# A change to a kernel

A Trainium2 kernel in Tile for eight cores. Each change is traced through the code before it is run; then its result is given, and at the end why.

## The inputs

From the reference program:

~~~python
kernel_name = 'mk_cond_resid_d2_seqx_r8_57bb48'
~~~

The reference program's inputs, by name, type and shape, before any split over the cores:

~~~text
x: bfloat16 [128, 32, 128]
cond_8: bfloat16 [128, 8]
L0_cond_W_base: bfloat16 [128, 128]
L0_cond_b_base: bfloat16 [128]
L0_cond_As: bfloat16 [8, 16, 128]
L0_cond_Bs: bfloat16 [8, 128, 16]
L1_cond_skill_gate: bfloat16 [8, 128, 512]
L1_cond_skill_up: bfloat16 [8, 128, 512]
L1_cond_skill_down: bfloat16 [8, 512, 128]
L1_cond_shared_gate: bfloat16 [128, 512]
L1_cond_shared_up: bfloat16 [128, 512]
L1_cond_shared_down: bfloat16 [512, 128]
~~~

## The kernel

This version passes the check below.

~~~python
import ml_dtypes
import numpy as np
import concourse.bass as bass
import concourse.tile as tile
from concourse import mybir
from concourse.dve_ops import TENSOR_TENSOR_REDUCE
from concourse.masks import make_identity
BF = mybir.dt.bfloat16
F32 = mybir.dt.float32
I32 = mybir.dt.int32
U32 = mybir.dt.uint32
U16 = mybir.dt.uint16
ACT = mybir.ActivationFunctionType
ALU = mybir.AluOpType
AX = mybir.AxisListType
ET = mybir.EngineType
R8 = ("core_a", "core_b", "hbm")
NS = 129
def input_shard_spec():
    return {"x": (R8, None, None), "cond_8": (R8, None)}
def _table():
    t = np.zeros((16, 192), np.float32)
    for s in range(16):
        t[s, 0:128] = 8.0 * ((np.arange(128) % 16) == s)
        t[s, 128:144] = s < np.arange(16)
        t[s, 128 + s] = -100.0
        t[s, 144] = 2.0 * s
    t[:, 145:153] = np.arange(8)
    t[:, 153:161] = 16 * np.arange(8) + 100
    t[:, 161:177] = np.arange(16) - 100
    return t.astype(ml_dtypes.bfloat16)
def kernel(tc: tile.TileContext, ins: dict, outs: list) -> None:
    nc = tc.nc
    out = outs[0]
    x, cond = ins["x"], ins["cond_8"]
    table = nc.inline_tensor(_table(), name="route_table")
    with (
        tc.sbuf_pool(name="const", bufs=1) as cp,
        tc.sbuf_pool(name="wts", bufs=1) as wp,
        tc.sbuf_pool(name="act", bufs=1) as ap,
        tc.sbuf_pool(name="work", bufs=3) as kp,
        tc.psum_pool(name="pg", bufs=3) as pg,
        tc.psum_pool(name="pu", bufs=2) as pu,
        tc.psum_pool(name="py", bufs=1) as py,
        tc.manual_schedule(),
    ):
        xtok = ap.tile([128, 4, 128], BF, name="xtok")
        nc.sync.dma_start(out=xtok[:].rearrange("p j f -> p (j f)"),
                          in_=x[:, :, :].rearrange("s t f -> (s t f)").rearrange("(p f) -> p f", p=128))
        as_ = cp.tile([128, 128], BF, name="as_")
        nc.sync.dma_start(out=as_[:], in_=ins["L0_cond_As"][:, :, :].rearrange("e r c -> (e r) c"))
        cond16 = cp.tile([16, 8], BF, name="cond16")
        nc.scalar.dma_start(out=cond16[:], in_=cond[:, :])
        bs = cp.tile([128, 8, 16], BF, name="bs")
        nc.scalar.dma_start(out=bs[:], in_=ins["L0_cond_Bs"][:, :, :].rearrange("e o r -> o e r"))
        nc.scalar.preload_act_table(ACT.Gelu_apprx_tanh)
        ct = cp.tile([16, 192], BF, name="ct")
        nc.gpsimd.dma_start(out=ct[:], in_=table[:, :])
        ident = cp.tile([128, 128], BF, name="ident")
        make_identity(nc, ident[:])
        wb = cp.tile([128, 128], BF, name="wb")
        nc.gpsimd.dma_start(out=wb[:], in_=ins["L0_cond_W_base"][:, :])
        bb = cp.tile([128, 1], BF, name="bb")
        nc.gpsimd.dma_start(out=bb[:], in_=ins["L0_cond_b_base"][:].rearrange("(p o) -> p o", o=1))
        sg = wp.tile([128, 512], BF, name="sg")
        su = wp.tile([128, 512], BF, name="su")
        sd = wp.tile([128, 4, 128], BF, name="sd")
        WG = [wp.tile([128, 2, 512], BF, name=f"wg{j}") for j in range(4)]
        WU = [wp.tile([128, 2, 512], BF, name=f"wu{j}") for j in range(4)]
        WD = [wp.tile([128, 2, 4, 128], BF, name=f"wd{j}") for j in range(4)]
        def ldg(t, n, j):
            nc.sync.dma_start(out=t[j][:], in_=ins[n][2 * j:2 * j + 2].rearrange("e h i -> h e i"))
        def ldd(j):
            nc.sync.dma_start(out=WD[j][:].rearrange("p e c h -> p e (c h)"),
                              in_=ins["L1_cond_skill_down"][2 * j:2 * j + 2].rearrange("e (p c) h -> p e (c h)", c=4))
        nc.sync.dma_start(out=sg[:], in_=ins["L1_cond_shared_gate"][:, :])
        ldg(WG, "L1_cond_skill_gate", 0)
        nc.sync.dma_start(out=su[:], in_=ins["L1_cond_shared_up"][:, :])
        ldg(WU, "L1_cond_skill_up", 0)
        nc.sync.dma_start(out=sd[:], in_=ins["L1_cond_shared_down"][:, :].rearrange("(p c) h -> p c h", c=4))
        ldd(0)
        for j in range(1, 4):
            ldg(WG, "L1_cond_skill_gate", j)
            ldg(WU, "L1_cond_skill_up", j)
            ldd(j)
        zz = cp.tile([128, 512], BF, name="zz")
        nc.vector.memset(zz[:], 0.0)
        ones = cp.tile([16, 128], F32, name="ones")
        nc.vector.memset(ones[:], 1.0)
        oneb = cp.tile([16, 128], BF, name="oneb")
        nc.vector.memset(oneb[:], 1.0)
        xbuf = ap.tile([128, 3, 512], BF, name="xbuf")
        nc.gpsimd.memset(xbuf[:, 0, :].bitcast(F32), 0.0)
        nc.gpsimd.memset(xbuf[:, 2, :].bitcast(F32), 0.0)
        x1T = xbuf[:, 1, :]
        YP, YR, YE = 776 * 2, NS * 16, 520 * 2
        yall = ap.tile([128, YP + 2 * YR + YE], BF, name="yall")
        nc.vector.memset(yall[:, 0:YP].bitcast(F32), 0.0)
        nc.vector.memset(yall[:, YP + 2 * YR:].bitcast(F32), 0.0)
        nc.gpsimd.memset(yall[:, YP:YP + 2 * YR].bitcast(F32), 0.0)
        ybuf = [yall[:, YP + YR * h:YP + YR * h + YR] for h in range(2)]
        regs = {}
        for en, vs in ((nc.tensor, (1, 2, 4, 8, 32)), (nc.scalar, (1, 2, 4, 256)), (nc.vector, (1, 4, 16, 256))):
            regs[en.engine] = {v: en.to_reg(v) for v in vs}
        wm = pu.tile([128, 1024], F32, name="wm", tag="u")
        def warm(n, w=512):
            for i in range(n):
                nc.tensor.matmul(wm[:, 0:w], lhsT=zz[:, 0:128], rhs=zz[:, 0:w], start=True, stop=True)
        warm(4)
        cf = cp.tile([16, 8], F32, name="cf")
        nc.vector.tensor_copy(cf[:], cond16[:])
        crep = cp.tile([16, 8, 16], BF, name="crep")
        nc.vector.tensor_copy(crep[:], cond16[:].unsqueeze(2).to_broadcast([16, 8, 16]))
        m8 = cp.tile([16, 8], F32, name="m8")
        nc.vector.max(out=m8[:], in_=cf[:])
        ix = cp.tile([16, 8], U32, name="ix")
        nc.vector.max_index(out=ix[:], in_max=m8[:], in_values=cf[:])
        dd = cp.tile([16, 2], F32, name="dd")
        nc.vector.tensor_sub(dd[:, 0:1], m8[:, 0:1], m8[:, 1:2])
        nc.vector.tensor_sub(dd[:, 1:2], m8[:, 1:2], m8[:, 0:1])
        ixf = cp.tile([16, 2], F32, name="ixf")
        nc.vector.tensor_copy(ixf[:], ix[:, 0:2])
        tp = pg.tile([128, 4, 128], BF, name="tp", tag="g")
        for j in range(4):
            nc.tensor.transpose(tp[:, j, :], xtok[:, j, :], ident[:])
        pr = pg.tile([128, 512], F32, name="pr", tag="g")
        nc.tensor.matmul(pr[:, 16:32], lhsT=crep[:].rearrange("s e r -> s (e r)"), rhs=ident[0:16, 0:16], start=True, stop=True)
        tq = pg.tile([128, 3, 128], BF, name="tq", tag="g")
        l0w = cp.tile([128, 3, 128], BF, name="l0w")
        nc.tensor.transpose(tq[:, 0, :], as_[:], ident[:])
        nc.scalar.copy(l0w[:, 0, :], tq[:, 0, :])
        xT = ap.tile([128, 128, 4], BF, name="xT")
        nc.vector.tensor_copy(xT[:, 0:64, :].rearrange("p t j -> p j t"), tp[:, :, 0:64])
        nc.scalar.copy(xT[:, 64:128, :].rearrange("p t j -> p j t"), tp[:, :, 64:128])
        xTh = [xT[:, 64 * i:64 * i + 64, :].rearrange("p t j -> p (t j)") for i in range(2)]
        w2 = cp.tile([128, 16], F32, name="w2")
        nc.vector.tensor_scalar_mul(w2[:], pr[:, 16:32], 2.0)
        ph = pu.tile([128, 2, 512], F32, name="ph", tag="u")
        warm(1, 256)
        for i in range(2):
            nc.tensor.matmul(ph[:, 0, 256 * i:256 * i + 256], lhsT=l0w[:, 0, :], rhs=xTh[i], start=True, stop=True)
        nc.tensor.transpose(tq[:, 2, :], wb[:], ident[:])
        nc.tensor.transpose(tq[:, 1, :], bs[:].rearrange("o e r -> o (e r)"), ident[:])
        nc.scalar.copy(l0w[:, 1:3, :], tq[:, 1:3, :])
        mk = cp.tile([16, 2, 8], BF, name="mk")
        nc.vector.tensor_tensor(out=mk[:], in0=ct[:, 145:153].unsqueeze(1).to_broadcast([16, 2, 8]),
                                in1=ixf[:].unsqueeze(2).to_broadcast([16, 2, 8]), op=ALU.is_equal)
        mm = cp.tile([16, 8], BF, name="mm")
        nc.vector.tensor_add(mm[:], mk[:, 0, :], mk[:, 1, :])
        nc.tensor.matmul(pr[0:16, 0:8], lhsT=ct[:, 128:144], rhs=mm[:], start=True, stop=True)
        nc.tensor.matmul(pr[:, 8:16], lhsT=oneb[:], rhs=mm[:], start=True, stop=True)
        hts = ap.tile([128, 16, 32], BF, name="hts")
        for i in range(2):
            nc.vector.tensor_tensor(out=hts[:, 8 * i:8 * i + 8, :], in0=ph[:, 0, 256 * i:256 * i + 256].rearrange("p (s t) -> p s t", t=32),
                                    in1=w2[:, 8 * i:8 * i + 8].unsqueeze(2).to_broadcast([128, 8, 32]), op=ALU.mult)
        bbf = cp.tile([128, 1], F32, name="bbf")
        nc.scalar.copy(bbf[:], bb[:])
        oo = cp.tile([16, 8, 16], BF, name="oo")
        nc.vector.tensor_tensor(out=oo[:], in0=pr[0:16, 0:8].unsqueeze(2).to_broadcast([16, 8, 16]),
                                in1=ct[:, 161:177].unsqueeze(1).to_broadcast([16, 8, 16]), op=ALU.is_equal)
        cnt = cp.tile([1, 24], I32, name="cnt")
        nc.vector.tensor_scalar(out=cnt[:, 0:8], in0=pr[0:1, 8:16], scalar1=1.0, scalar2=None, op0=ALU.max)
        nc.vector.tensor_scalar(out=cnt[:, 8:16], in0=pr[0:1, 8:16], scalar1=1.0, scalar2=16.0, op0=ALU.max, op1=ALU.mult)
        nc.vector.tensor_scalar(out=cnt[:, 16:24], in0=pr[0:1, 8:16], scalar1=1.0, scalar2=64.0, op0=ALU.max, op1=ALU.mult)
        warm(2, 256)
        main0 = pg.tile([128, 256], F32, name="main0", tag="g")
        pi = py.tile([128, 512], F32, name="pi", tag="y")
        xl = cp.tile([16, 8], BF, name="xl")
        xi = cp.tile([128, 8], U16, name="xi")
        for i in range(2):
            o = main0[:] if i == 0 else ph[:, 1, 0:256]
            nc.tensor.matmul(o, lhsT=ident[:], rhs=xTh[i], start=True, stop=False)
            nc.tensor.matmul(o, lhsT=l0w[:, 2, :], rhs=xTh[i], start=False, stop=False)
            nc.tensor.matmul(o, lhsT=l0w[:, 1, :], rhs=hts[:, 8 * i:8 * i + 8, :].rearrange("p s t -> p (s t)"), start=False, stop=True)
            nc.scalar.activation(out=x1T[:, 256 * i:256 * i + 256], in_=o, func=ACT.Identity, bias=bbf[:], scale=1.0)
            if i == 0:
                for e in range(8):
                    nc.tensor.matmul(pi[0:16, 16 + e:17 + e], lhsT=oo[:, e, :], rhs=ct[:, 144:145], start=True, stop=True)
                nc.vector.tensor_copy(xl[:], pi[0:16, 16:24])
        nc.tensor.matmul(pi[:, 0:8], lhsT=ct[:, 0:128], rhs=xl[:], start=True, stop=True)
        nc.vector.tensor_copy(xi[:], pi[:, 0:8])
        th = cp.tile([16, 2], F32, name="th")
        nc.scalar.activation(out=th[:], in_=dd[:], func=ACT.Tanh, scale=0.5)
        xs = ap.tile([128, 8, 16, 32], BF, name="xs")
        for j in range(4):
            nc.gpsimd.indirect_copy(xs[:, 2 * j:2 * j + 2].rearrange("p e s t -> p (e s t)").bitcast(F32).rearrange("p (n t) -> p n t", t=16),
                                    x1T.bitcast(F32).rearrange("p (s t) -> p s t", t=16), xi[:, 2 * j:2 * j + 2], i_know_this_is_slow=True)
        def loads(eng_type, lo, hi):
            _, vals = nc.values_load_multi_w_load_instructions(
                cnt[0:1, lo:hi], engines=[eng_type], min_val=1, max_val=1024,
                skip_runtime_bounds_check_because="counts are clamped to 1..16 where they are computed")
            return vals
        pe_r, pe_o, ac_i, ac_o, dv_i, dv_o, dv_y, dv_w = [], [], [], [], [], [], [], []
        def pe_shapes():
            r = regs[ET.PE]
            pc = loads(ET.PE, 0, 16)
            for e in range(0, 8, 2):
                sr_ = [nc.tensor.shape_register(2 * e + i) for i in range(4)]
                one = (r[1], r[1])
                nc.tensor.move_shape(sr_, [sh for d in range(2) for sh in (
                    [(r[1], r[2]), (r[4], r[8]), (r[32], pc[e + d]), one], [(r[1], pc[8 + e + d]), one, one, one])])
                pe_r.extend([sr_[0], sr_[2]])
                pe_o.extend([sr_[1], sr_[3]])
        def act_shapes():
            r = regs[ET.Activation]
            acv = loads(ET.Activation, 8, 16)
            for e in range(0, 8, 2):
                sr_ = [nc.scalar.shape_register(2 * e + i) for i in range(4)]
                one = (r[1], r[1])
                nc.scalar.move_shape(sr_, [sh for d in range(2) for sh in (
                    [(r[1], acv[e + d]), (r[256], r[2]), one, one], [(r[4], acv[e + d]), (r[1], r[2]), one, one])])
                ac_i.extend([sr_[0], sr_[2]])
                ac_o.extend([sr_[1], sr_[3]])
        def dve_shapes():
            r = regs[ET.DVE]
            dvv = loads(ET.DVE, 0, 24)
            for e in range(8):
                rg = [nc.vector.shape_register(4 * e + i) for i in range(4)]
                one = (r[1], r[1])
                nc.vector.move_shape(rg, [[(r[256], r[4]), (r[1], dvv[8 + e]), one, one], [(r[1], dvv[16 + e]), one, one, one],
                                          [(r[1], dvv[8 + e]), one, one, one], [(0, r[16]), (r[1], dvv[e]), one, one]])
                dv_i.append(rg[0])
                dv_o.append(rg[1])
                dv_y.append(rg[2])
                dv_w.append(rg[3])
        hs = ap.tile([128, 4, 512], BF, name="hs")
        def shared_gu(cc):
            u = pu.tile([128, 2, 512], F32, name="u_s", tag="u")
            ge = kp.tile([128, 2, 512], BF, name="ge_s", tag="ge")
            for k in range(2):
                g = pg.tile([128, 512], F32, name="g_s", tag="g")
                nc.tensor.matmul(g[:], lhsT=sg[:, bass.ds(2 * cc + k, 128, step=4)], rhs=x1T, start=True, stop=True)
                nc.scalar.activation(out=ge[:, k, :], in_=g[:], func=ACT.Gelu_apprx_tanh)
            for k in range(2):
                nc.tensor.matmul(u[:, k, :], lhsT=su[:, bass.ds(2 * cc + k, 128, step=4)], rhs=x1T, start=True, stop=True)
            return u, ge
        def shared_mul(cc, u, ge):
            for k in range(2):
                nc.vector.tensor_tensor(out=hs[:, 2 * cc + k, :], in0=ge[:, k, :], in1=u[:, k, :], op=ALU.mult)
        us0, ge0 = shared_gu(0)
        wk = cp.tile([16, 2], F32, name="wk")
        nc.vector.tensor_scalar(out=wk[:], in0=th[:], scalar1=0.5, scalar2=0.5, op0=ALU.mult, op1=ALU.add)
        sr = cp.tile([16, 8], F32, name="sr")
        nc.vector.tensor_add(sr[:], pr[0:16, 0:8], ct[:, 153:161])
        pd = cp.tile([16, 2, 8], F32, name="pd")
        nc.vector.tensor_tensor(out=pd[:], in0=mk[:], in1=sr[:].unsqueeze(1).to_broadcast([16, 2, 8]), op=ALU.mult)
        sid = cp.tile([16, 2], F32, name="sid")
        nc.vector.reduce_sum(out=sid[:], in_=pd[:], axis=AX.X)
        sidb = cp.tile([16, 2], BF, name="sidb")
        nc.vector.tensor_copy(sidb[:], sid[:])
        pw = cp.tile([16, 2, 8], F32, name="pw")
        nc.vector.tensor_tensor(out=pw[:], in0=mk[:], in1=wk[:].unsqueeze(2).to_broadcast([16, 2, 8]), op=ALU.mult)
        we = cp.tile([16, 8], F32, name="we")
        nc.vector.tensor_add(we[:], pw[:, 0, :], pw[:, 1, :])
        wt = cp.tile([16, 8, 16], F32, name="wt")
        nc.vector.tensor_tensor(out=wt[:], in0=oo[:], in1=we[:].unsqueeze(2).to_broadcast([16, 8, 16]), op=ALU.mult)
        nc.tensor.matmul(pi[:, 8:10], lhsT=ct[:, 0:128], rhs=sidb[:], start=True, stop=True)
        nc.tensor.matmul(pi[:, 128:256], lhsT=ones[:], rhs=wt[:].rearrange("p a b -> p (a b)"), start=True, stop=True)
        ciA = cp.tile([128, 2], U16, name="ciA")
        nc.vector.tensor_scalar(out=ciA[:], in0=pi[:, 8:10], scalar1=768.0, scalar2=None, op0=ALU.min)
        ciB = cp.tile([128, 2], U16, name="ciB")
        nc.vector.tensor_scalar(out=ciB[:], in0=pi[:, 8:10], scalar1=-760.0, scalar2=0.0, op0=ALU.add, op1=ALU.max)
        ws = cp.tile([128, 128], F32, name="ws")
        nc.vector.tensor_copy(ws[:], pi[:, 128:256])
        shared_mul(0, us0, ge0)
        us1, ge1 = shared_gu(1)
        shared_mul(1, us1, ge1)
        pe_shapes()
        act_shapes()
        dve_shapes()
        x1v = x1T.rearrange("p (t h j) -> p h j t", h=2, j=2)
        hsv = hs[:].rearrange("p c (t h j) -> p c h j t", h=2, j=2)
        acc = py.tile([128, 2, 256], F32, name="acc", tag="y")
        base = ap.tile([128, 2, 256], F32, name="base")
        def base_mm():
            for h in range(2):
                for j in range(2):
                    nc.tensor.matmul(acc[:, h, 128 * j:128 * j + 128], lhsT=x1v[:, h, j], rhs=ident[:], start=(h == 0 and j == 0), stop=False, skip_group_check=True)
            for h in range(2):
                for j in range(2):
                    for c in range(4):
                        nc.tensor.matmul(acc[:, h, 128 * j:128 * j + 128], lhsT=hsv[:, c, h, j], rhs=sd[:, c, :], start=False, stop=(c == 3), skip_group_check=True)
            nc.scalar.copy(base[:], acc[:])
        units = [(e, h) for e in range(8) for h in range(2)]
        G, U, GE, HH, Y = {}, {}, {}, {}, {}
        def rhs(i):
            e, h = units[i]
            return xs[:, e].rearrange("p s (q h j) -> p h s q j", h=2, j=2)[:, h].shape_from_register(pe_r[e])
        def mm_g(i, cc):
            e, h = units[i]
            G[i, cc] = pg.tile([128, 2, 256], F32, name="g_e", tag="g")
            for k in range(2):
                nc.tensor.matmul(G[i, cc][:, k, :].shape_from_register(pe_o[e]), lhsT=WG[e // 2][:, e % 2, bass.ds(2 * cc + k, 128, step=4)],
                                 rhs=rhs(i), start=True, stop=True)
        def mm_u(i):
            e, h = units[i]
            U[i] = pu.tile([128, 4, 256], F32, name="u_e", tag="u")
            for c in range(4):
                nc.tensor.matmul(U[i][:, c, :].shape_from_register(pe_o[e]), lhsT=WU[e // 2][:, e % 2, bass.ds(c, 128, step=4)],
                                 rhs=rhs(i), start=True, stop=True)
        def gelu(i):
            e, h = units[i]
            GE[i] = kp.tile([128, 256, 4], BF, name="ge_e", tag="ge")
            for cc in range(2):
                nc.scalar.activation(out=GE[i][:, :, 2 * cc:2 * cc + 2].rearrange("p f k -> p k f").shape_from_register(ac_o[e]),
                                     in_=G[i, cc][:].shape_from_register(ac_i[e]), func=ACT.Gelu_apprx_tanh)
        def mul(i):
            e, h = units[i]
            HH[i] = kp.tile([128, 4, 256], BF, name="hh", tag="hh")
            nc.vector.custom_op(TENSOR_TENSOR_REDUCE, out=HH[i][:].rearrange("p c f -> p f c").shape_from_register(dv_i[e]),
                                in0=U[i][:].rearrange("p c f -> p f c").shape_from_register(dv_i[e]),
                                in1=GE[i][:].rearrange("p f c -> p (f c)").shape_from_register(dv_o[e]), s0=0.0, s1=1.0)
        def mm_d(i):
            e, h = units[i]
            for c in range(4):
                nc.tensor.matmul(yps[:, h, :].shape_from_register(pe_o[e]), lhsT=WD[e // 2][:, e % 2, c, :],
                                 rhs=HH[i][:, c, :].shape_from_register(pe_o[e]), start=(c == 0), stop=(c == 3))
        def yev(i):
            e, h = units[i]
            o = 16 * (16 * e + (1 if e >= 6 else 0))
            nc.vector.custom_op(TENSOR_TENSOR_REDUCE, out=ybuf[h][:, o:o + 256].shape_from_register(dv_y[e]),
                                in0=ws[:, 16 * e:16 * e + 16].unsqueeze(2).to_broadcast([128, 16, 16]).shape_from_register(dv_w[e]),
                                in1=yps[:, h, :].shape_from_register(dv_y[e]), s0=0.0, s1=1.0)
        yg = [ap.tile([128, 2, 32, 16], BF, name=f"yg{h}") for h in range(2)]
        def ygather(h, b):
            sl = ybuf[h][:, 1536 * b:1552 + 512 * b]
            nc.gpsimd.indirect_copy(yg[h][:, b].rearrange("p n t -> p (n t)").bitcast(F32).rearrange("p (n t) -> p n t", t=8),
                                    sl.bitcast(F32).rearrange("p (s t) -> p s t", t=8), (ciB if b else ciA)[:], i_know_this_is_slow=True)
        def combine(fin, h, b):
            v = yg[h][:, b].rearrange("p (k s) (q j) -> p k j (s q)", k=2, j=2)
            for j in range(2):
                for k in range(2):
                    nc.tensor.matmul(fin[:, 128 * j:128 * j + 128], lhsT=v[:, k, j], rhs=ident[:], start=(b == 0 and j == 0 and k == 0),
                                     stop=(b == 1 and k == 1), skip_group_check=True)
        n = len(units)
        mm_g(0, 0)
        mm_g(0, 1)
        base_mm()
        yps = py.tile([128, 2, 256], F32, name="yps", tag="y")
        mm_u(0)
        fin = {}
        for i in range(n):
            gelu(i)
            mul(i)
            if i > 0:
                yev(i - 1)
            if i + 1 < n:
                mm_g(i + 1, 0)
                mm_u(i + 1)
                mm_g(i + 1, 1)
            mm_d(i)
            if 12 <= i < 14:
                ygather(i - 12, 0)
        yev(n - 1)
        osb = ap.tile([128, 2, 256], BF, name="osb")
        every = [ap.tile([128, 8, 256], BF, name=f"every{h}") for h in range(2)]
        fin = [pg.tile([128, 512], F32, name=f"fin{h}", tag="g") for h in range(2)]
        for h in range(2):
            combine(fin[h], h, 0)
        for h in range(2):
            ygather(h, 1)
            combine(fin[h], h, 1)
            nc.vector.tensor_tensor(out=osb[:, h, :], in0=fin[h][:, 0:256], in1=base[:, h, :], op=ALU.add)
        with tc.collective(replica_groups=[list(range(8))], shared_outs=[every[0][:], every[1][:]], sems=2) as cc:
            for h in range(2):
                cc.remote_dma_broadcast_einops(every[h][:], osb[:, h, :], remote_sem=cc.sems[h], repeat="R p f -> S p R f")
            for h in range(2):
                cc.wait_inc(cc.sems[h], 16, acquire=[every[h][:]])
        ov = out[:, :, :].rearrange("b t f -> (b t f)").rearrange("(r p h f) -> h p r f", r=8, p=128, h=2)
        for h in range(2):
            nc.sync.dma_start(out=ov[h], in_=every[h][:])
~~~

## The check

Each version is built for the chip and then run in the instruction-level simulator with its race detector on. The run must end, and the outputs must be finite and agree with the reference within bounds. A version can fail by a data race, a semaphore race, a deadlock, NaN or inf, wrong values, a read of memory that it has not written, or a refusal by the build. The simulator fills memory that was never written with NaN and refuses most reads of bytes that still belong to an earlier tile. Tile gives a tile its slot at its first write; tiles of one tag take their slots in the order in which the code first writes them, while other ready work may be reordered; a deadlock over slots is found when the kernel is built. The race detector takes semaphore waits and drains, with what follows from them, as order. Queue order serves between TensorE's matmuls and transposes, except in the row-tile case below; on another engine it does not order a compute instruction's write after an earlier compute instruction's read, whatever the distance. It also counts as data races, when nothing orders them, two engines on one PSUM bank and 32-partition quadrant, reads included; two matmuls from different row tiles of one tiling mode into one bank and quadrant; and two Pool instructions in which different Q7 cores both read or both write the same 16 partitions, the cores being counted from each operand's start partition. A wait on an engine's compute instruction covers its earlier compute instructions. Most reads of SBUF or PSUM bytes last written under another tensor's name are refused, padding included.

## Change 1, to the kernel above

~~~diff
--- before.py
+++ after.py
@@ -99,14 +99,15 @@
         nc.vector.memset(yall[:, YP + 2 * YR:].bitcast(F32), 0.0)
         nc.gpsimd.memset(yall[:, YP:YP + 2 * YR].bitcast(F32), 0.0)
         ybuf = [yall[:, YP + YR * h:YP + YR * h + YR] for h in range(2)]
-        regs = {}
-        for en, vs in ((nc.tensor, (1, 2, 4, 8, 32)), (nc.scalar, (1, 2, 4, 256)), (nc.vector, (1, 4, 16, 256))):
-            regs[en.engine] = {v: en.to_reg(v) for v in vs}
         wm = pu.tile([128, 1024], F32, name="wm", tag="u")
         def warm(n, w=512):
             for i in range(n):
                 nc.tensor.matmul(wm[:, 0:w], lhsT=zz[:, 0:128], rhs=zz[:, 0:w], start=True, stop=True)
         warm(4)
+        warm(1, 256)
+        regs = {}
+        for en, vs in ((nc.tensor, (1, 2, 4, 8, 32)), (nc.scalar, (1, 2, 4, 256)), (nc.vector, (1, 4, 16, 256))):
+            regs[en.engine] = {v: en.to_reg(v) for v in vs}
         cf = cp.tile([16, 8], F32, name="cf")
         nc.vector.tensor_copy(cf[:], cond16[:])
         crep = cp.tile([16, 8, 16], BF, name="crep")
@@ -135,13 +136,15 @@
         xTh = [xT[:, 64 * i:64 * i + 64, :].rearrange("p t j -> p (t j)") for i in range(2)]
         w2 = cp.tile([128, 16], F32, name="w2")
         nc.vector.tensor_scalar_mul(w2[:], pr[:, 16:32], 2.0)
-        ph = pu.tile([128, 2, 512], F32, name="ph", tag="u")
-        warm(1, 256)
+        ph = [pu.tile([128, 1024], F32, name="ph0", tag="u"), pg.tile([128, 256], F32, name="ph1", tag="g")]
+        warm(2, 256)
         for i in range(2):
-            nc.tensor.matmul(ph[:, 0, 256 * i:256 * i + 256], lhsT=l0w[:, 0, :], rhs=xTh[i], start=True, stop=True)
+            nc.tensor.matmul(ph[i][:, 0:256], lhsT=l0w[:, 0, :], rhs=xTh[i], start=True, stop=True)
         nc.tensor.transpose(tq[:, 2, :], wb[:], ident[:])
         nc.tensor.transpose(tq[:, 1, :], bs[:].rearrange("o e r -> o (e r)"), ident[:])
         nc.scalar.copy(l0w[:, 1:3, :], tq[:, 1:3, :])
+        th = cp.tile([16, 2], F32, name="th")
+        nc.scalar.activation(out=th[:], in_=dd[:], func=ACT.Tanh, scale=0.5)
         mk = cp.tile([16, 2, 8], BF, name="mk")
         nc.vector.tensor_tensor(out=mk[:], in0=ct[:, 145:153].unsqueeze(1).to_broadcast([16, 2, 8]),
                                 in1=ixf[:].unsqueeze(2).to_broadcast([16, 2, 8]), op=ALU.is_equal)
@@ -150,25 +153,41 @@
         nc.tensor.matmul(pr[0:16, 0:8], lhsT=ct[:, 128:144], rhs=mm[:], start=True, stop=True)
         nc.tensor.matmul(pr[:, 8:16], lhsT=oneb[:], rhs=mm[:], start=True, stop=True)
         hts = ap.tile([128, 16, 32], BF, name="hts")
-        for i in range(2):
-            nc.vector.tensor_tensor(out=hts[:, 8 * i:8 * i + 8, :], in0=ph[:, 0, 256 * i:256 * i + 256].rearrange("p (s t) -> p s t", t=32),
+        def hscale(i):
+            nc.vector.tensor_tensor(out=hts[:, 8 * i:8 * i + 8, :], in0=ph[i][:, 0:256].rearrange("p (s t) -> p s t", t=32),
                                     in1=w2[:, 8 * i:8 * i + 8].unsqueeze(2).to_broadcast([128, 8, 32]), op=ALU.mult)
+        hscale(0)
+        hscale(1)
         bbf = cp.tile([128, 1], F32, name="bbf")
         nc.scalar.copy(bbf[:], bb[:])
         oo = cp.tile([16, 8, 16], BF, name="oo")
         nc.vector.tensor_tensor(out=oo[:], in0=pr[0:16, 0:8].unsqueeze(2).to_broadcast([16, 8, 16]),
                                 in1=ct[:, 161:177].unsqueeze(1).to_broadcast([16, 8, 16]), op=ALU.is_equal)
+        wk = cp.tile([16, 2], F32, name="wk")
+        nc.vector.tensor_scalar(out=wk[:], in0=th[:], scalar1=0.5, scalar2=0.5, op0=ALU.mult, op1=ALU.add)
+        sr = cp.tile([16, 8], F32, name="sr")
+        nc.vector.tensor_add(sr[:], pr[0:16, 0:8], ct[:, 153:161])
         cnt = cp.tile([1, 24], I32, name="cnt")
         nc.vector.tensor_scalar(out=cnt[:, 0:8], in0=pr[0:1, 8:16], scalar1=1.0, scalar2=None, op0=ALU.max)
         nc.vector.tensor_scalar(out=cnt[:, 8:16], in0=pr[0:1, 8:16], scalar1=1.0, scalar2=16.0, op0=ALU.max, op1=ALU.mult)
         nc.vector.tensor_scalar(out=cnt[:, 16:24], in0=pr[0:1, 8:16], scalar1=1.0, scalar2=64.0, op0=ALU.max, op1=ALU.mult)
-        warm(2, 256)
+        pw = cp.tile([16, 2, 8], F32, name="pw")
+        nc.vector.tensor_tensor(out=pw[:], in0=mk[:], in1=wk[:].unsqueeze(2).to_broadcast([16, 2, 8]), op=ALU.mult)
+        pd = cp.tile([16, 2, 8], F32, name="pd")
+        nc.vector.tensor_tensor(out=pd[:], in0=mk[:], in1=sr[:].unsqueeze(1).to_broadcast([16, 2, 8]), op=ALU.mult)
+        we = cp.tile([16, 8], F32, name="we")
+        nc.vector.tensor_add(we[:], pw[:, 0, :], pw[:, 1, :])
+        sid = cp.tile([16, 2], BF, name="sid")
+        with nc.allow_low_precision(reason="slot ids are integers below 128: exact in bf16"):
+            nc.vector.tensor_reduce(out=sid[:], in_=pd[:], axis=AX.X, op=ALU.add)
+        wt = cp.tile([16, 8, 16], F32, name="wt")
+        warm(1, 256)
         main0 = pg.tile([128, 256], F32, name="main0", tag="g")
         pi = py.tile([128, 512], F32, name="pi", tag="y")
         xl = cp.tile([16, 8], BF, name="xl")
         xi = cp.tile([128, 8], U16, name="xi")
         for i in range(2):
-            o = main0[:] if i == 0 else ph[:, 1, 0:256]
+            o = main0[:] if i == 0 else ph[0][:, 512:768]
             nc.tensor.matmul(o, lhsT=ident[:], rhs=xTh[i], start=True, stop=False)
             nc.tensor.matmul(o, lhsT=l0w[:, 2, :], rhs=xTh[i], start=False, stop=False)
             nc.tensor.matmul(o, lhsT=l0w[:, 1, :], rhs=hts[:, 8 * i:8 * i + 8, :].rearrange("p s t -> p (s t)"), start=False, stop=True)
@@ -177,10 +196,17 @@
                 for e in range(8):
                     nc.tensor.matmul(pi[0:16, 16 + e:17 + e], lhsT=oo[:, e, :], rhs=ct[:, 144:145], start=True, stop=True)
                 nc.vector.tensor_copy(xl[:], pi[0:16, 16:24])
+                nc.vector.tensor_tensor(out=wt[:], in0=oo[:], in1=we[:].unsqueeze(2).to_broadcast([16, 8, 16]), op=ALU.mult)
         nc.tensor.matmul(pi[:, 0:8], lhsT=ct[:, 0:128], rhs=xl[:], start=True, stop=True)
+        nc.tensor.matmul(pi[:, 8:10], lhsT=ct[:, 0:128], rhs=sid[:], start=True, stop=True)
         nc.vector.tensor_copy(xi[:], pi[:, 0:8])
-        th = cp.tile([16, 2], F32, name="th")
-        nc.scalar.activation(out=th[:], in_=dd[:], func=ACT.Tanh, scale=0.5)
+        nc.tensor.matmul(pi[:, 128:256], lhsT=ones[:], rhs=wt[:].rearrange("p a b -> p (a b)"), start=True, stop=True)
+        ciA = cp.tile([128, 2], U16, name="ciA")
+        nc.vector.tensor_scalar(out=ciA[:], in0=pi[:, 8:10], scalar1=768.0, scalar2=None, op0=ALU.min)
+        ciB = cp.tile([128, 2], U16, name="ciB")
+        nc.vector.tensor_scalar(out=ciB[:], in0=pi[:, 8:10], scalar1=-760.0, scalar2=0.0, op0=ALU.add, op1=ALU.max)
+        ws = cp.tile([128, 128], F32, name="ws")
+        nc.vector.tensor_copy(ws[:], pi[:, 128:256])
         xs = ap.tile([128, 8, 16, 32], BF, name="xs")
         for j in range(4):
             nc.gpsimd.indirect_copy(xs[:, 2 * j:2 * j + 2].rearrange("p e s t -> p (e s t)").bitcast(F32).rearrange("p (n t) -> p n t", t=16),
@@ -224,55 +250,14 @@
                 dv_y.append(rg[2])
                 dv_w.append(rg[3])
         hs = ap.tile([128, 4, 512], BF, name="hs")
-        def shared_gu(cc):
-            u = pu.tile([128, 2, 512], F32, name="u_s", tag="u")
-            ge = kp.tile([128, 2, 512], BF, name="ge_s", tag="ge")
-            for k in range(2):
-                g = pg.tile([128, 512], F32, name="g_s", tag="g")
-                nc.tensor.matmul(g[:], lhsT=sg[:, bass.ds(2 * cc + k, 128, step=4)], rhs=x1T, start=True, stop=True)
-                nc.scalar.activation(out=ge[:, k, :], in_=g[:], func=ACT.Gelu_apprx_tanh)
-            for k in range(2):
-                nc.tensor.matmul(u[:, k, :], lhsT=su[:, bass.ds(2 * cc + k, 128, step=4)], rhs=x1T, start=True, stop=True)
-            return u, ge
-        def shared_mul(cc, u, ge):
-            for k in range(2):
-                nc.vector.tensor_tensor(out=hs[:, 2 * cc + k, :], in0=ge[:, k, :], in1=u[:, k, :], op=ALU.mult)
-        us0, ge0 = shared_gu(0)
-        wk = cp.tile([16, 2], F32, name="wk")
-        nc.vector.tensor_scalar(out=wk[:], in0=th[:], scalar1=0.5, scalar2=0.5, op0=ALU.mult, op1=ALU.add)
-        sr = cp.tile([16, 8], F32, name="sr")
-        nc.vector.tensor_add(sr[:], pr[0:16, 0:8], ct[:, 153:161])
-        pd = cp.tile([16, 2, 8], F32, name="pd")
-        nc.vector.tensor_tensor(out=pd[:], in0=mk[:], in1=sr[:].unsqueeze(1).to_broadcast([16, 2, 8]), op=ALU.mult)
-        sid = cp.tile([16, 2], F32, name="sid")
-        nc.vector.reduce_sum(out=sid[:], in_=pd[:], axis=AX.X)
-        sidb = cp.tile([16, 2], BF, name="sidb")
-        nc.vector.tensor_copy(sidb[:], sid[:])
-        pw = cp.tile([16, 2, 8], F32, name="pw")
-        nc.vector.tensor_tensor(out=pw[:], in0=mk[:], in1=wk[:].unsqueeze(2).to_broadcast([16, 2, 8]), op=ALU.mult)
-        we = cp.tile([16, 8], F32, name="we")
-        nc.vector.tensor_add(we[:], pw[:, 0, :], pw[:, 1, :])
-        wt = cp.tile([16, 8, 16], F32, name="wt")
-        nc.vector.tensor_tensor(out=wt[:], in0=oo[:], in1=we[:].unsqueeze(2).to_broadcast([16, 8, 16]), op=ALU.mult)
-        nc.tensor.matmul(pi[:, 8:10], lhsT=ct[:, 0:128], rhs=sidb[:], start=True, stop=True)
-        nc.tensor.matmul(pi[:, 128:256], lhsT=ones[:], rhs=wt[:].rearrange("p a b -> p (a b)"), start=True, stop=True)
-        ciA = cp.tile([128, 2], U16, name="ciA")
-        nc.vector.tensor_scalar(out=ciA[:], in0=pi[:, 8:10], scalar1=768.0, scalar2=None, op0=ALU.min)
-        ciB = cp.tile([128, 2], U16, name="ciB")
-        nc.vector.tensor_scalar(out=ciB[:], in0=pi[:, 8:10], scalar1=-760.0, scalar2=0.0, op0=ALU.add, op1=ALU.max)
-        ws = cp.tile([128, 128], F32, name="ws")
-        nc.vector.tensor_copy(ws[:], pi[:, 128:256])
-        shared_mul(0, us0, ge0)
-        us1, ge1 = shared_gu(1)
-        shared_mul(1, us1, ge1)
         pe_shapes()
         act_shapes()
         dve_shapes()
         x1v = x1T.rearrange("p (t h j) -> p h j t", h=2, j=2)
         hsv = hs[:].rearrange("p c (t h j) -> p c h j t", h=2, j=2)
-        acc = py.tile([128, 2, 256], F32, name="acc", tag="y")
         base = ap.tile([128, 2, 256], F32, name="base")
         def base_mm():
+            acc = pg.tile([128, 2, 256], F32, name="acc", tag="g")
             for h in range(2):
                 for j in range(2):
                     nc.tensor.matmul(acc[:, h, 128 * j:128 * j + 128], lhsT=x1v[:, h, j], rhs=ident[:], start=(h == 0 and j == 0), stop=False, skip_group_check=True)
@@ -280,8 +265,8 @@
                 for j in range(2):
                     for c in range(4):
                         nc.tensor.matmul(acc[:, h, 128 * j:128 * j + 128], lhsT=hsv[:, c, h, j], rhs=sd[:, c, :], start=False, stop=(c == 3), skip_group_check=True)
-            nc.scalar.copy(base[:], acc[:])
-        units = [(e, h) for e in range(8) for h in range(2)]
+            return acc
+        units = [("s", 0), ("s", 1)] + [(e, h) for e in range(8) for h in range(2)]
         G, U, GE, HH, Y = {}, {}, {}, {}, {}
         def rhs(i):
             e, h = units[i]
@@ -289,34 +274,53 @@
         def mm_g(i, cc):
             e, h = units[i]
             G[i, cc] = pg.tile([128, 2, 256], F32, name="g_e", tag="g")
+            if e == "s":
+                nc.tensor.matmul(G[i, cc][:].rearrange("p k f -> p (k f)"), lhsT=sg[:, bass.ds(2 * h + cc, 128, step=4)], rhs=x1T, start=True, stop=True)
+                return
             for k in range(2):
                 nc.tensor.matmul(G[i, cc][:, k, :].shape_from_register(pe_o[e]), lhsT=WG[e // 2][:, e % 2, bass.ds(2 * cc + k, 128, step=4)],
                                  rhs=rhs(i), start=True, stop=True)
         def mm_u(i):
             e, h = units[i]
             U[i] = pu.tile([128, 4, 256], F32, name="u_e", tag="u")
+            if e == "s":
+                for k in range(2):
+                    nc.tensor.matmul(U[i][:, 2 * k:2 * k + 2, :].rearrange("p k f -> p (k f)"), lhsT=su[:, bass.ds(2 * h + k, 128, step=4)], rhs=x1T, start=True, stop=True)
+                return
             for c in range(4):
                 nc.tensor.matmul(U[i][:, c, :].shape_from_register(pe_o[e]), lhsT=WU[e // 2][:, e % 2, bass.ds(c, 128, step=4)],
                                  rhs=rhs(i), start=True, stop=True)
-        def gelu(i):
-            e, h = units[i]
-            GE[i] = kp.tile([128, 256, 4], BF, name="ge_e", tag="ge")
-            for cc in range(2):
-                nc.scalar.activation(out=GE[i][:, :, 2 * cc:2 * cc + 2].rearrange("p f k -> p k f").shape_from_register(ac_o[e]),
-                                     in_=G[i, cc][:].shape_from_register(ac_i[e]), func=ACT.Gelu_apprx_tanh)
+        def gelu(i, cc):
+            e, h = units[i]
+            if cc == 0:
+                GE[i] = kp.tile([128, 256, 4], BF, name="ge_e", tag="ge")
+            if e == "s":
+                nc.scalar.activation(out=GE[i][:].rearrange("p f c -> p (f c)")[:, 512 * cc:512 * cc + 512],
+                                     in_=G[i, cc][:].rearrange("p k f -> p (k f)"), func=ACT.Gelu_apprx_tanh)
+                return
+            nc.scalar.activation(out=GE[i][:, :, 2 * cc:2 * cc + 2].rearrange("p f k -> p k f").shape_from_register(ac_o[e]),
+                                 in_=G[i, cc][:].shape_from_register(ac_i[e]), func=ACT.Gelu_apprx_tanh)
         def mul(i):
             e, h = units[i]
+            if e == "s":
+                nc.vector.tensor_tensor(out=hs[:, 2 * h:2 * h + 2, :].rearrange("p c f -> p (c f)"), in0=GE[i][:].rearrange("p f c -> p (f c)"),
+                                        in1=U[i][:].rearrange("p c f -> p (c f)"), op=ALU.mult)
+                return
             HH[i] = kp.tile([128, 4, 256], BF, name="hh", tag="hh")
             nc.vector.custom_op(TENSOR_TENSOR_REDUCE, out=HH[i][:].rearrange("p c f -> p f c").shape_from_register(dv_i[e]),
                                 in0=U[i][:].rearrange("p c f -> p f c").shape_from_register(dv_i[e]),
                                 in1=GE[i][:].rearrange("p f c -> p (f c)").shape_from_register(dv_o[e]), s0=0.0, s1=1.0)
         def mm_d(i):
             e, h = units[i]
+            if e == "s":
+                return
             for c in range(4):
                 nc.tensor.matmul(yps[:, h, :].shape_from_register(pe_o[e]), lhsT=WD[e // 2][:, e % 2, c, :],
                                  rhs=HH[i][:, c, :].shape_from_register(pe_o[e]), start=(c == 0), stop=(c == 3))
         def yev(i):
             e, h = units[i]
+            if e == "s":
+                return
             o = 16 * (16 * e + (1 if e >= 6 else 0))
             nc.vector.custom_op(TENSOR_TENSOR_REDUCE, out=ybuf[h][:, o:o + 256].shape_from_register(dv_y[e]),
                                 in0=ws[:, 16 * e:16 * e + 16].unsqueeze(2).to_broadcast([128, 16, 16]).shape_from_register(dv_w[e]),
@@ -335,22 +339,30 @@
         n = len(units)
         mm_g(0, 0)
         mm_g(0, 1)
-        base_mm()
+        mm_u(0)
+        mm_g(1, 0)
+        mm_u(1)
         yps = py.tile([128, 2, 256], F32, name="yps", tag="y")
-        mm_u(0)
-        fin = {}
         for i in range(n):
-            gelu(i)
+            for cc in range(2):
+                gelu(i, cc)
+            if i == 10:
+                nc.scalar.copy(base[:], acc[:])
             mul(i)
-            if i > 0:
-                yev(i - 1)
+            if i >= 2:
+                yev(i - 2)
             if i + 1 < n:
-                mm_g(i + 1, 0)
-                mm_u(i + 1)
                 mm_g(i + 1, 1)
+            if i + 2 < n:
+                mm_g(i + 2, 0)
+                mm_u(i + 2)
             mm_d(i)
-            if 12 <= i < 14:
-                ygather(i - 12, 0)
+            if i == 9:
+                acc = base_mm()
+            if units[i] == (6, 1):
+                ygather(0, 0)
+                ygather(1, 0)
+        yev(n - 2)
         yev(n - 1)
         osb = ap.tile([128, 2, 256], BF, name="osb")
         every = [ap.tile([128, 8, 256], BF, name=f"every{h}") for h in range(2)]
~~~

### Trace

1. Hunks in the diff's order.
 - `regs` moves below `warm(4)` and one `warm(1, 256)` into `wm` is added.
 - `ph` becomes a list: `ph0` (tag "u", two banks) and `ph1` (tag "g"); the warm-up there grows to 2; `th` moves up.
 - `hscale` reads `ph[i]`; `wk`, `sr`, `pw`, `pd`, `we` and `sid` move up; `sid` becomes a bf16 reduction and `sidb` goes.
 - `main0` stays; the second output is `ph[0][:, 512:768]`; `wt`, `ciA`, `ciB`, `ws` and their `pi` matmuls move ahead of the gathers.
 - `shared_gu` and `shared_mul` go; `acc` leaves tag "y" for tag "g" and is made inside `base_mm`.
 - `units` gains `("s",0)` and `("s",1)`, with branches in each stage; `gelu` takes `cc`.
 - The loop runs two units ahead for G(i,0) and U; `yev` lags by 2; `base_mm` runs at i=9, the copy at i=10, the first gathers at unit (6,1).

2. PSUM space. pg has 3 tiles of at most 2 KiB (3 banks), pu has 2 of 4 KiB (4 banks), py has 1. That is 8 of 8, unchanged by the diff, since `ph0` is 4 KiB and `ph1` and `acc` each fit one bank.

3. Tag "u". First writes run `wm`, `ph0`, U(0), U(1). The late `warm(1, 256)` still writes `wm`, which holds its own slot beside `ph0`. U(0) needs `wm` finished, and its last matmul is earlier in TensorE order. U(1) needs `ph0` finished; its last reader is the Identity activation with i=1, which depends only on earlier work. Does hscale(0) meet the second main matmul in a bank? `[:, 0:256]` is bank 0 of `ph0` and `[:, 512:768]` is bank 1, and that matmul also needs `hts`.

4. Tag "g" in the prologue. First writes run `tp`, `pr`, `tq`, `ph1`, `main0`. `ph1` takes the slot of `tp`, whose two readers are the `xT` copies that `ph1` needs anyway. At `main0`, `pr` has its last reads in `sr` and `cnt`, and `tq` in the `l0w[:, 1:3, :]` copy; all stand earlier in the code. G(0,0), G(0,1) and G(1,0) then use the free slot and those of `ph1` and `main0`, whose readers are hscale(1) and the activation.

5. Moved small values. `th` reads `dd`, written far above. `wk` reads `th`, now above it. `sr` reads `pr[0:16, 0:8]` after its matmul. `pw` needs `mk` and `wk`, `pd` needs `mk` and `sr`, and `wt` needs `oo` and `we`; each is defined and written first. Is the bf16 `sid` exact? Each row of `pd` has one nonzero, 16·e plus a rank, at most 127, and bf16 holds it; the sum adds zeros. `allow_low_precision` wraps the reduction, so that builder check is addressed. `lhsT=ct` and `rhs=sid` are both bf16 on 16 partitions.

6. `pi` bank. Three matmul outputs, columns 0:8, 8:10 and 128:256, each with start and stop, do not accumulate on one another, and by the Trainium skill's PSUM page a start clears bits, not data. `xi` is copied between the second and third; the third has to wait for this read of the same bank, which the bank-level tracking gives. VectorE issues `xl`, `wt`, `xi`, `ciA`, `ciB`, `ws`; the third matmul needs `wt`, which precedes `xi`, so no cycle forms. `yps` takes this slot at mm_d(2), after `ws`.

7. Shared units. G(0,cc) is 512 columns of chunk 2h+cc. GE flat columns 512·cc to 512·cc+512 hold it. U planes 2k and 2k+1 flatten to bank k, chunk 2h+k. `hs[:, 2h:2h+2, :]` flattens to 1024 in the same order. For h=1 the chunks are 2 and 3. `mul` has one PSUM input and one SBUF input, both starting at partition 0, which VectorE accepts. `mm_d` and `yev` return for "s", so `HH[0]` and `pe_o["s"]` are never looked up.

8. Loop by hand, G slots. Before i=0: G(0,0), G(0,1), G(1,0), all three slots. At i=0 the two gelus free two; G(1,1) and G(2,0) fill them. At i=8 the state ends as G(9,0), G(9,1), G(10,0). At i=9 gelu(9) frees two; G(10,1) and G(11,0) fill them. Then `base_mm` wants a fourth tile, `acc`, with three live. Is this a deadlock?

9. The slot that `acc` takes is G(10,0)'s, freed by gelu(10,0), which stands later in the code. TensorE stops at the first `base_mm` matmul. ScalarE's next item is gelu(10,0): its input was written at i=8, and GE(10) needs GE(7), freed by mul(7). mul(7) needs U(7), written at i=5. None of it waits on `acc`, so gelu(10,0) runs and `acc` gets its slot. G(10,1) also stands before `base_mm`, so gelu(10,1) runs too. The ScalarE copy to `base` then waits for `acc`, whose inputs `hs` and `x1T` are long done. G(11,1) takes the slot freed by gelu(10,1), and G(12,0) the one `acc` leaves after the copy. The wait graph has no cycle. A builder that placed everything in strict code order over all engines would stop here; the printed rule lets other ready work move ahead of a waiting first write. How `manual_schedule()` narrows that is not in the printed lines.

10. U slots. U(i+2) is first written at i, after mul(i) has read U(i); two are live. HH lives from mul(i) to mm_d(i), and three slots are enough.

11. `yps`. At i=4 the order is mul(4), yev(2) reading half 0, mm_d(4) writing half 0. mm_d(3) wrote half 1 at i=3 in the same bank, so yev(2) beside mm_d(3) would be a bank conflict if unordered. Both are accesses to one tensor and one bank by two engines, and Tile serializes such a pair whatever the columns. mm_d(4) starting clears the bits of half 1, but that group has stopped and its data stay for yev(3). Last trips: i=17 does yev(15) and mm_d(17); then yev(16) and yev(17) follow. All sixteen expert units are evacuated.

12. First gathers. Unit (6,1) is i=15. By then yev(13), unit (5,1), has been issued. `ygather(h, 0)` reads columns 0 to 1552; expert 5 ends at 1536, slot 96 holds the memset zeros, and expert 6 starts at 1552. yev(14) therefore touches nothing the gather reads, and both halves are complete. Index 768 over 8 words is slot 96, inside the slice.

13. `acc` accumulation. Only the first matmul starts, clearing the bank; the other column blocks overwrite and later ones add. One bank holds the whole tile, and `base` is written at i=10 before the final additions. The `fin` tiles come after all G are read, so two slots are free for them.

14. Weighing. Values, indices and first reads line up. The riskiest new access is the first write of `acc` at i=9 with three live G tiles; it is closed by `gelu(i, cc)` at i=10, which depends on nothing behind `base_mm`. The remaining doubt is a slot deadlock at build, possible only under strict code order over all engines. The forecast is a pass.

Verdict before the run: it passes the check (chance of passing: 76 in 100).

### Result

The version passed the check.

## Why change 1 passed

A near version deadlocked:

~~~text
concourse.bass_interp.DeadlockException: Deadlock detected!
Tile acc_647 (needed by I-648, InstMatmult from kernel.py::263) is waiting for a slot of tag 'g' of pool 'pg' (bufs=3); all of that tag's slots are held by g_e_614, g_e_632, g_e_635.
If the tiles on a line above must be live at the same time, raise bufs= for their tag or give some of them another tag.
Core 0, ins I-649, InstMatmult from kernel.py::263 deadlocked waiting for instruction I-648, InstMatmult from kernel.py::263 to start in instruction I-649
Core 0, ins I-650, InstMatmult from kernel.py::263 deadlocked waiting for instruction I-649, InstMatmult from kernel.py::263 to start in instruction I-650
[cut]
~~~

From that version to this one:

~~~diff
--- before.py
+++ after.py
@@ -266,5 +266,5 @@
                     for c in range(4):
                         nc.tensor.matmul(acc[:, h, 128 * j:128 * j + 128], lhsT=hsv[:, c, h, j], rhs=sd[:, c, :], start=False, stop=(c == 3), skip_group_check=True)
-            nc.scalar.copy(base[:], acc[:])
+            return acc
         units = [("s", 0), ("s", 1)] + [(e, h) for e in range(8) for h in range(2)]
         G, U, GE, HH, Y = {}, {}, {}, {}, {}
@@ -347,4 +347,6 @@
             for cc in range(2):
                 gelu(i, cc)
+            if i == 10:
+                nc.scalar.copy(base[:], acc[:])
             mul(i)
             if i >= 2:
@@ -357,5 +359,5 @@
             mm_d(i)
             if i == 9:
-                base_mm()
+                acc = base_mm()
             if units[i] == (6, 1):
                 ygather(0, 0)
~~~

The weak place is the first write of `acc`, now tag "g" in pool `pg` with `bufs=3`. At i = 9 three G tiles are live: G(10,0), G(10,1) and G(11,0). `acc` therefore needs a slot that only a gelu of unit 10 can free, and `gelu(i, cc)` for i = 10 stands after `base_mm()` in the code.

TensorE can stop there safely because ScalarE has no base work in front of those gelus: `base_mm` ends in `return acc`, and `nc.scalar.copy(base[:], acc[:])` is issued under `if i == 10:` after both gelus. Their G inputs were written before `acc`, so they run and free the slot; the matmuls follow, then the copy.

The near version had the copy inside `base_mm`, ahead of gelu(10,0) on ScalarE. Copy waited for `acc`, `acc` for a slot, and the slot for a gelu behind the copy. Its message says `acc_647` waits for tag 'g' with all slots held by `g_e_614`, `g_e_632`, `g_e_635`, likely those three tiles. That a tile gets its slot at its first write is stated under the check, and that all three slots were held is in the message. The quoted part of the message shows no ScalarE instruction, but the two versions differ only in where the copy to `base` is issued, and that alone turned the deadlock into a pass; this bears out that the copy held up the gelus behind it.

On a chip. No chip run of this version is shown, and a pass in the simulator leaves that open.

The trace in hindsight. The forecast was right. Step 9 decided it: "ScalarE's next item is gelu(10,0)". Step 14 credits `gelu(i, cc)` and omits the position of the copy after it, the line the near version lacked.

Step 5 is false in "Each row of pd has one nonzero": expert 0 with rank 0 gives 16·0 + 0 = 0, so at most one; the exactness up to 127 stands. Step 6 is false in "Three matmul outputs": `pi` also takes eight one-column outputs at 16:24, read into `xl`; the ordering conclusion stands. Two steps are loose in a detail that changes nothing. In step 3, of the three matmuls into `ph[0][:, 512:768]` only the last reads `hts`, and the different banks are enough. In step 4, the matmul into `ph1` reads only `xTh[1]`, the ScalarE copy; the VectorE copy is needed by the `ph0` matmul ahead of it on TensorE.

Step 9's remark on `manual_schedule()` rested on unprinted lines. The result settles its doubt about a slot deadlock at the build for this version.

To carry over. When a tile joins a full PSUM tag, list the live tiles at its first write and check that, on the engine that frees the needed slot, no instruction waiting for the new tile stands ahead of the freeing read.
